# A change to a kernel

A Trainium2 kernel in Tile for eight cores. Each change is traced through the code before it is run; then its result is given, and at the end why.

## The inputs

From the reference program:

~~~python
kernel_name = 'mk_adj_preln_d2_adj_r2_2d1a14'
~~~

The reference program's inputs, by name, type and shape, before any split over the cores:

~~~text
x: bfloat16 [2048, 512]
adj: bfloat16 [2048, 2048]
L0_gnn_W_seq: bfloat16 [512, 512]
L0_gnn_a1: bfloat16 [32]
L0_gnn_a2: bfloat16 [32]
L0_gnn_W_out: bfloat16 [512, 512]
L0_gnn_b_out: bfloat16 [512]
L1_gnn_W: bfloat16 [8, 512, 64]
L1_gnn_a1: bfloat16 [8, 64]
L1_gnn_a2: bfloat16 [8, 64]
L1_gnn_W1: bfloat16 [256, 512]
L1_gnn_b1: bfloat16 [256]
L1_gnn_W2: bfloat16 [128, 256]
L1_gnn_b2: bfloat16 [128]
L1_gnn_W3: bfloat16 [256, 128]
L1_gnn_b3: bfloat16 [256]
L1_gnn_W4: bfloat16 [512, 256]
L1_gnn_b4: bfloat16 [512]
~~~

## The kernel

This version passes the check below. Parts that the changes do not touch are left out, as marked.

~~~python
from contextlib import ExitStack
import concourse.bass as bass
from concourse import mybir
from concourse.replica_groups import get_cc_xor_peer_info
BF = mybir.dt.bfloat16
F16 = mybir.dt.float16
F32 = mybir.dt.float32
U32 = mybir.dt.uint32
AL = mybir.AluOpType
AF = mybir.ActivationFunctionType
AX = mybir.AxisListType
N = 2048
D = 512
NC = 8
CL = 50.0
ALPHA = 0.2
ET = 5
EC = ET * 128
ZC = 80
NS0, NS1 = 32, 8
C0, C1 = NS0 * 8, NS1 * 8
CC = C0 + C1
def input_shard_spec():
    return {}
def kernel(tc, ins, outs):
    nc = tc.nc
    out = outs[0]
    pid = nc.sync.partition_id()
    with ExitStack() as st:
        cp = st.enter_context(tc.tile_pool(name="const", bufs=1))
        wk = st.enter_context(tc.tile_pool(name="work", bufs=2))
        pp = st.enter_context(tc.tile_pool(name="ptile", bufs=3))
        dp = st.enter_context(tc.tile_pool(name="dram", bufs=1, space=bass.MemoryType.DRAM))
        ps = st.enter_context(tc.tile_pool(name="ps", bufs=2, space=bass.MemoryType.PSUM))
        pb = st.enter_context(tc.tile_pool(name="pb", bufs=6, space=bass.MemoryType.PSUM))
        ET_ = mybir.EngineType
        st.enter_context(tc.manual_schedule(engines={ET_.SP, ET_.DVE, ET_.Activation, ET_.PE, ET_.Pool}))
        def big(shape, name, dt=F32):
            return pb.tile(shape, dt, tag="big", name=name)
        def sml(shape, name, dt=F32):
            return ps.tile(shape, dt, tag="ps", name=name)
        wseq = cp.tile([128, 4, D], BF, name="wseq")
        nc.scalar.dma_start(wseq[:], ins["L0_gnn_W_seq"][:, :].rearrange("(k p) d -> p k d", p=128))
        xs = cp.tile([128, 2, D], BF, name="xs")
        xv = ins["x"][:, :].rearrange("(t p c) d -> c p t d", t=2, c=NC)[bass.ds(pid, 1)].squeeze(0)
        nc.sync.dma_start(xs[:], xv)
        ar0 = cp.tile([128, 2, 32], BF, name="ar0")
        nc.scalar.dma_start(ar0[:, 0], ins["L0_gnn_a1"][:].partition_broadcast(128))
        nc.scalar.dma_start(ar0[:, 1], ins["L0_gnn_a2"][:].partition_broadcast(128))
        anat = cp.tile([128, 2, N], BF, name="anat")
        av = ins["adj"][:, :].rearrange("(t p c) j -> c p t j", t=2, c=NC)[bass.ds(pid, 1)].squeeze(0)
        for t in range(2):
            nc.sync.dma_start(anat[:, t], av[:, t])
        ac1 = cp.tile([128, 4, 2], BF, name="ac1")
        w1l = cp.tile([128, 4, 8, 64], BF, name="w1l")
        wout = cp.tile([128, 4, D], BF, name="wout")
        W1n = cp.tile([128, 2, 512], BF, name="W1n")
        W2n = cp.tile([128, 1, 256], BF, name="W2n")
        W3n = cp.tile([128, 2, 128], BF, name="W3n")
        W4n = cp.tile([128, 4, 256], BF, name="W4n")
        bor = cp.tile([1, 512], BF, name="bor")
        b4b = cp.tile([128, 512], BF, name="b4b")
        bcb = cp.tile([128, 5], BF, name="bcb")
        def late_loads():
            nc.gpsimd.memset(w1l[0:1, 0, 0, 0:1], 0.0)
            for k in range(4):
                nc.sync.dma_start(w1l[:, k], ins["L1_gnn_W"][:, k * 128:(k + 1) * 128, :].rearrange("h p d -> p h d"))
            with nc.allow_non_contiguous_dma(reason="column layout"):
                for s, nm in enumerate(("L1_gnn_a1", "L1_gnn_a2")):
                    nc.sync.dma_start(ac1[:, :, s], ins[nm][:, :].flatten().rearrange("(k p) -> p k", p=128))
                for nm, o, n in (("L1_gnn_b1", 0, 2), ("L1_gnn_b2", 2, 1), ("L1_gnn_b3", 3, 2)):
                    nc.sync.dma_start(bcb[:, o:o + n], ins[nm][:].rearrange("(k p) -> p k", p=128))
        def later_loads():
            nc.sync.dma_start(wout[:], ins["L0_gnn_W_out"][:, :].rearrange("(k p) d -> p k d", p=128))
            nc.sync.dma_start(bor[:], ins["L0_gnn_b_out"][:].unsqueeze(0))
            nc.sync.dma_start(W1n[:], ins["L1_gnn_W1"][:, :].rearrange("(t p) k -> p t k", p=128))
            nc.sync.dma_start(W2n[:, 0], ins["L1_gnn_W2"][:, :])
            nc.sync.dma_start(W3n[:], ins["L1_gnn_W3"][:, :].rearrange("(t p) k -> p t k", p=128))
            nc.sync.dma_start(W4n[:], ins["L1_gnn_W4"][:, :].rearrange("(t p) k -> p t k", p=128))
            nc.sync.dma_start(b4b[:], ins["L1_gnn_b4"][:].partition_broadcast(128))
        def iota(dst, pattern, base=0, cm=0):
            nc.gpsimd.iota(dst, pattern=pattern, base=base, channel_multiplier=cm, allow_small_or_imprecise_dtypes=True)
        def blkdiag(H, name):
            dh = D // H
            m = wk.tile([128, 4, H], BF, tag="bm" + name, name=name, bufs=1)
            nc.gpsimd.memset(m[:], 1.0)
            nc.gpsimd.affine_select(out=m[:], in_=m[:], compare_op=AL.is_ge, fill=0.0, base=0, pattern=[[128, 4], [-dh, H]], channel_multiplier=1)
            nc.gpsimd.affine_select(out=m[:], in_=m[:], compare_op=AL.is_ge, fill=0.0, base=dh - 1, pattern=[[-128, 4], [dh, H]], channel_multiplier=-1)
            return m
        def warm(n):
            dps = sml([128, 512], "dps")
            for _ in range(n):
                nc.tensor.matmul(dps[:], lhsT=dum[:, 0:128], rhs=dum[:], start=True, stop=True)
        def tr4(src, name="pt", pool=None):
            pt = (pool or sml)([128, 4, 128], name, BF)
            for k in range(4):
                nc.tensor.transpose(pt[:, k], src[:, k * 128:(k + 1) * 128], ident[:])
            return pt
        def copy(eng, dst, src):
            if eng is nc.scalar:
                eng.copy(dst, src)
            else:
                eng.tensor_copy(dst, src)
        def fold_t(W, k, eng, pool=None):
            pt = tr4(W[:, k], pool=pool)
            wt = wk.tile([128, 4, 128], BF, tag="wt", name="wt", bufs=4)
            copy(eng, wt[:], pt[:])
            return wt
        def fold_m(pw, wt, bl, k):
            for o in range(4):
                nc.tensor.matmul(pw[:, k], lhsT=wt[:, o], rhs=bl[:, o].rearrange("p s h -> p (s h)"), start=(o == 0), stop=(o == 3))
        def fold_out(pw, H, name):
            wa = cp.tile([128, 4, 2, 2 * H], BF, name=name)
            nc.scalar.copy(wa[:, :, 0], pw[:])
            nc.vector.tensor_tensor(wa[:, :, 1], pw[:], wa[:, :, 0], AL.subtract)
            return wa
        def rstd(var, name):
            rs = cp.tile([128, 1], F32, name=name)
            ve = wk.tile([128, 1], F32, tag="ve", name="ve")
            nc.gpsimd.tensor_scalar(ve[:], var, 1e-5, None, AL.add)
            nc.gpsimd.tensor_tensor(rs[:], ve[:], mhalf[:], AL.pow)
            return rs
        def stats(src):
            bst = wk.tile([128, 6], F32, tag="bst", name="bst")
            nc.vector.bn_stats(bst[:], src)
            mv = wk.tile([128, 2], F32, tag="bmv", name="bmv")
            nc.vector.bn_aggr(mv[:], bst[:])
            return mv
        def proj(hT, W, wa, t, H):
            sl = slice(t * 128, (t + 1) * 128)
            psc = sml([128, 2 * H], "psc")
            for k in range(4):
                for s in range(2):
                    nc.tensor.matmul(psc[:], lhsT=hT[:, k, sl], rhs=wa[:, k, s], start=(k == 0 and s == 0), stop=(k == 3 and s == 1))
            pv = big([128, D], "pv")
            for k in range(4):
                nc.tensor.matmul(pv[:], lhsT=hT[:, k, sl], rhs=W[:, k], start=(k == 0), stop=(k == 3))
            return psc, pv
        def payload(pay, rr, pr, rs, t, H):
            psc, pv = pr
            dh = D // H
            HW = H * (dh + 1)
            sc = wk.tile([128, 32], F32, tag="sc", name="sc")
            nc.vector.tensor_scalar(sc[:, 0:2 * H], psc[:], rs[:], None, AL.mult)
            cl = wk.tile([128, 32], F32, tag="cl", name="cl")
            nc.vector.tensor_scalar(cl[:, 0:2 * H], sc[:, 0:2 * H], CL, -CL, AL.min, AL.max)
            vf = pay[:, HW - H:HW]
            nc.scalar.activation(vf, cl[:, H:2 * H], AF.Exp, scale=ALPHA)
            nc.scalar.activation(pay[:, HW:HW + 2 * H].rearrange("p (h u) -> p h u", u=2), cl[:, H:2 * H].unsqueeze(2).to_broadcast([128, H, 2]), AF.Exp, scale=1 - ALPHA)
            nc.scalar.activation(rr[:, t], cl[:, 0:H], AF.Exp, scale=-(1 - ALPHA))
            nc.vector.scalar_tensor_tensor(pay[:, 0:D].rearrange("p (d h) -> p h d", h=H), pv[:].rearrange("p (h d) -> p h d", h=H), rs[:], vf.unsqueeze(2).to_broadcast([128, H, dh]), AL.mult, AL.mult)
        def coll(outs_, n):
            return tc.collective(replica_groups=[list(range(NC))], shared_outs=outs_, sems=n)
        def send(cc, i, dst, src):
            cc.remote_dma_broadcast_einops(dst, src, remote_sem=cc.sems[i], repeat="R p f -> S R p f" if dst.shape[0] == NC else "R p f -> S p R f")
        PW0 = 33 * 16 + 32
        PW1 = 65 * 8 + 16
        ident = cp.tile([128, 128], BF, name="ident")
        nc.gpsimd.memset(ident[:], 0.0)
        nc.gpsimd.affine_select(out=ident[:], in_=ident[:], compare_op=AL.not_equal, fill=1.0, base=0, pattern=[[-1, 128]], channel_multiplier=1)
        m0 = blkdiag(16, "m0")
        dum = cp.tile([128, 512], BF, name="dum")
        nc.vector.memset(dum[:], 0.0)
        ones = cp.tile([128, 256], BF, name="ones")
        nc.vector.memset(ones[:], 1.0)
        mhalf = cp.tile([128, 1], F32, name="mhalf")
        nc.vector.memset(mhalf[:], -0.5)
        wrm = cp.tile([1, 1], F32, name="wrm")
        nc.scalar.activation(wrm[:], ones[0:1, 0:1], AF.Exp)
        warm(8)
        dmask = wk.tile([128, 32], BF, tag="dmask", name="dmask", bufs=1)
        with nc.allow_low_precision("sum of a one-hot row"):
            nc.vector.tensor_reduce(dmask[:], ident[:].rearrange("p (q d) -> p d q", q=4), AX.X, AL.add)
        am = wk.tile([128, 2, 32], BF, tag="am", name="am", bufs=1)
        nc.vector.tensor_tensor(am[:], ar0[:], dmask[:].unsqueeze(1).to_broadcast([128, 2, 32]), AL.mult)
        ac0 = cp.tile([128, 2], F32, name="ac0")
        nc.vector.tensor_reduce(ac0[:], am[:], AX.X, AL.add)
        bl0 = cp.tile([128, 4, 2, 16], BF, name="bl0")
        for s in range(2):
            nc.vector.tensor_scalar(bl0[:, :, s], m0[:], ac0[:, s:s + 1], None, AL.mult)
        tri = cp.tile([128, 128], F32, name="tri")
        nc.gpsimd.memset(tri[:], 1.0)
        nc.gpsimd.affine_select(out=tri[:], in_=tri[:], compare_op=AL.is_gt, fill=0.0, base=0, pattern=[[1, 128]], channel_multiplier=-1)
        iotam = cp.tile([128, 128], BF, name="iotam")
        iota(iotam[:].rearrange("p (a b) -> p a b", a=2), [[0, 2], [1, 64]])
        iotax = cp.tile([128, 128], BF, name="iotax")
        iota(iotax[:].rearrange("p (a b) -> p a b", a=8), [[0, 8], [1, 16]], base=64)
        ev0 = [cp.tile([128, NC, PW0], BF, name=f"ev0{t}") for t in range(2)]
        cctx = coll([e[:] for e in ev0], 2)
        cc = cctx.__enter__()
        hT0 = cp.tile([128, 4, 256], BF, name="hT0")
        wts = [fold_t(wseq, k, nc.vector if k == 0 else nc.scalar, big) for k in range(4)]
        rs0, hrs = [], []
        for t in range(2):
            mv = stats(xs[:, t])
            hr = wk.tile([128, D], BF, tag="hr", name="hr")
            nc.vector.tensor_scalar(hr[:], xs[:, t], mv[:, 0:1], 0.0, AL.subtract, AL.max)
            rs0.append(rstd(mv[:, 1:2], f"rs0{t}"))
            warm(1)
            pth = tr4(hr)
# ... lines 201 to 207 left out
        wa0 = cp.tile([128, 4, 2, 32], BF, name="wa0")
        nc.scalar.copy(wa0[:, :, 0], pw[:])
        nc.vector.tensor_tensor(wa0[:, :, 1], pw[:], wa0[:, :, 0], AL.subtract)
        nc.scalar.copy(hT0[:, :, 128:256], pth[:])
        warm(1)
        keyrow = cp.tile([128, N], F16, name="keyrow")
        iota(keyrow[:].rearrange("p (m c) -> p m c", c=NC), [[1, 256], [256, NC]], base=1)
        r0 = cp.tile([128, 2, 16], BF, name="r0")
        tab0 = dp.tile([N, PW0], BF, name="tab0")
        prj = [proj(hT0, wseq, wa0, t, 16) for t in range(2)]
        for t in range(2):
            pay = cp.tile([128, PW0], BF, name=f"pay0{t}")
            payload(pay, r0, prj[t], rs0[t], t, 16)
            send(cc, t, ev0[t][:], pay[:])
        for t in range(2):
            cc.wait_inc(cc.sems[t], 16, acquire=[ev0[t][:]])
        cctx.__exit__(None, None, None)
        late_loads()
        for t in range(2):
            nc.sync.dma_start(tab0[:].rearrange("(r t p) w -> t p r w", t=2, p=128)[t], ev0[t][:])
        later_loads()
        m8 = cp.tile([128, 8], F32, name="m8")
        nc.gpsimd.memset(m8[:], 1.0)
        nc.gpsimd.affine_select(out=m8[:], in_=m8[:], compare_op=AL.is_ge, fill=0.0, base=0, pattern=[[-16, 8]], channel_multiplier=1)
        nc.gpsimd.affine_select(out=m8[:], in_=m8[:], compare_op=AL.is_ge, fill=0.0, base=15, pattern=[[16, 8]], channel_multiplier=-1)
        iotae = cp.tile([128, EC], F16, name="iotae")
        iota(iotae[:], [[1, EC]])
        iotap1 = cp.tile([128, ET], F32, name="iotap1")
        iota(iotap1[:], [[128, ET]], base=1, cm=1)
        zer = cp.tile([128, CC], F16, name="zer")
        nc.gpsimd.memset(zer[:], 0.0)
        xm1 = cp.tile([128, 2, D], F32, name="xm1")
        for t in range(2):
            nc.gpsimd.tensor_scalar(xm1[:, t], xs[:, t], -1.0, None, AL.add)
        Obf = cp.tile([128, 33, 16], BF, name="Obf")
        nc.gpsimd.memset(Obf[:], 0.0)
        Obx = cp.tile([128, 33, 16], BF, name="Obx")
        bcf = cp.tile([128, 5], F32, name="bcf")
        nc.gpsimd.tensor_copy(bcf[:], bcb[:])
        m1 = blkdiag(8, "m1")
        bl1 = cp.tile([128, 4, 2, 8], BF, name="bl1")
        for s in range(2):
            nc.gpsimd.tensor_tensor(bl1[:, :, s], m1[:], ac1[:, :, s:s + 1].to_broadcast([128, 4, 8]), AL.mult)
        deg = cp.tile([128, 2], F32, name="deg")
        for t in range(2):
            dj = wk.tile([128, N], BF, tag="dj", name="dj", bufs=1)
            nc.scalar.activation(dj[:], anat[:, t], AF.Copy, accum_out=deg[:, t:t + 1])
        cand = cp.tile([128, CC], F16, name="cand")
        key0 = cp.tile([128, N], F16, name="key0")
        nc.vector.tensor_tensor(key0[:], anat[:, 0], keyrow[:], AL.mult)
        for s in range(NS0):
            nc.vector.max(cand[:, s * 8:(s + 1) * 8], key0[:].rearrange("p (k s) -> p s k", s=NS0)[:, s])
        z = cp.tile([128, 2], F32, name="z")
        nc.vector.tensor_scalar(z[:], deg[:], 0.0, None, AL.is_equal)
        zn = cp.tile([128, 1], F32, name="zn")
        nc.vector.tensor_tensor(zn[:], z[:, 0:1], z[:, 1:2], AL.add)
        pzo = sml([128, 1], "pzo")
        nc.tensor.matmul(pzo[:], lhsT=tri[:], rhs=zn[:], start=True, stop=True)
        key1 = cp.tile([128, N], F16, name="key1")
        nc.vector.tensor_tensor(key1[:], anat[:, 1], keyrow[:], AL.mult)
        zoff = cp.tile([128, 2], F32, name="zoff")
        nc.vector.tensor_copy(zoff[:, 0:1], pzo[:])
        nc.vector.tensor_tensor(zoff[:, 1:2], pzo[:], z[:, 0:1], AL.add)
        Zm = cp.tile([128, 2, 128], BF, name="Zm")
        Zx = cp.tile([128, 2, 128], BF, name="Zx")
        for t in range(2):
            nc.vector.tensor_scalar(Zm[:, t], iotam[:], zoff[:, t:t + 1], z[:, t:t + 1], AL.is_equal, AL.mult)
            nc.vector.tensor_scalar(Zx[:, t], iotax[:], zoff[:, t:t + 1], z[:, t:t + 1], AL.is_equal, AL.mult)
        rzb = cp.tile([128, 16 * ZC], BF, name="rzb")
# ... lines 277 to 285 left out
        ZT = cp.tile([128, 2, 2, 128], BF, name="ZT")
# ... lines 287 to 291 left out
        zd = cp.tile([128, 2, 2], BF, name="zd")
        nc.vector.tensor_copy(zd[:], z[:].unsqueeze(2).to_broadcast([128, 2, 2]))
        zT2 = cp.tile([2, 2, 128], BF, name="zT2")
# ... lines 295 to 303 left out
        def chunk_p(jc):
            t, c = jc // 8, jc % 8
            ev = ev0[t]
            P = pp.tile([128, 16 * ZC], BF, tag="P", name="P")
            pd = ev[:, c, 528:560].rearrange("p (h u) -> p h u", u=2).unsqueeze(2)
            for lo, n in ((0, 64), (1024, 16)):
                sl = slice(lo, lo + 16 * n)
                nc.vector.tensor_tensor(P[:, sl].rearrange("p (h y u) -> p h y u", h=16, u=2), rzb[:, sl].rearrange("p (h y u) -> p h y u", h=16, u=2), pd.to_broadcast([128, 16, n // 2, 2]), AL.max)
            Ps[jc] = P
        def chunk_m(jc):
            t, c = jc // 8, jc % 8
            P = Ps[jc]
            vv = ev0[t][:, c, 0:528].rearrange("p (d h) -> p h d", h=16)
            for b in range(8):
                nc.tensor.matmul(Om[b // 4][:, b % 4], lhsT=P[:, 128 * b:128 * b + 128], rhs=vv[:, 2 * b:2 * b + 2], start=(jc == 0 and b % 4 == 0), stop=(jc == 15), skip_group_check=True)
            for b in range(2):
                nc.tensor.matmul(Ox[b][:], lhsT=P[:, 1024 + 128 * b:1152 + 128 * b], rhs=vv[:, 8 * b:8 * b + 8], start=(jc == 0), stop=(jc == 15))
        def chunk(jc):
            chunk_p(jc)
            chunk_m(jc)
        nz = cp.tile([128, CC], F16, name="nz")
        nc.vector.tensor_scalar(nz[:], cand[:], 0.0, None, AL.is_gt)
        cs = cp.tile([128, CC], F16, name="cs")
        nc.vector.tensor_tensor_scan(cs[:], nz[:], zer[:], 0.0, AL.add, AL.add)
        cnt = cp.tile([128, 1], F32, name="cnt")
# ... lines 329 to 331 left out
        csnz = cp.tile([128, CC], F16, name="csnz")
        nc.vector.tensor_tensor(csnz[:], cs[:], nz[:], AL.mult)
        chunk(0)
        off = cp.tile([128, 2], F32, name="off")
        nc.vector.tensor_copy(off[:, 0:1], poff[:])
        nc.vector.tensor_tensor(off[:, 1:2], poff[:], cnt[:], AL.add)
        ra = wk.tile([128, EC], F16, tag="ra", name="ra", bufs=1)
        nc.vector.tensor_scalar(ra[:], iotae[:], off[:, 0:1], None, AL.is_ge)
        offc = cp.tile([128, 2], F16, name="offc")
        nc.vector.tensor_copy(offc[:, 0:1], off[:, 0:1])
        nc.vector.tensor_copy(offc[:, 1:2], cs[:, C0 - 1:C0])
        REh = cp.tile([128, EC], F16, name="REh")
        nc.vector.scalar_tensor_tensor(REh[:], iotae[:], off[:, 1:2], ra[:], AL.is_lt, AL.mult)
        RE = cp.tile([128, EC], BF, name="RE")
        nc.gpsimd.tensor_copy(RE[:], REh[:])
        ids = cp.tile([128, ET], F32, name="ids")
        S = cp.tile([128, ET, 2, 128], BF, name="S")
        te = cp.tile([128, 2, ET], F32, name="te")
        idx = cp.tile([128, ET], U32, name="idx")
        rank = cp.tile([128, ET], F32, name="rank")
# ... lines 352 to 355 left out
        def gmat(k):
            Rk = REh[:, k * 128:(k + 1) * 128]
            pool = sml if k % 2 else big
            g1 = pool([128, CC], "g1")
            nc.tensor.matmul(g1[:], lhsT=Rk, rhs=csnz[:], start=True, stop=True)
            g2 = pool([128, CC], "g2")
            nc.tensor.matmul(g2[:], lhsT=Rk, rhs=cand[:], start=True, stop=True)
            g2s = wk.tile([128, CC], F32, tag="g2s", name="g2s")
            nc.scalar.copy(g2s[:], g2[:])
            gs[k] = g1, g2s
        def gid(k):
            g1, g2s = gs[k]
            junk = wk.tile([128, CC], F32, tag="junk", name="junk", bufs=1)
            nc.vector.scalar_tensor_tensor(junk[:], g1[:], rank[:, k:k + 1], g2s[:], AL.is_equal, AL.mult, accum_out=ids[:, k:k + 1])
# ... lines 370 to 387 left out
        def edge_r(rr, H, name):
            pr = sml([128, ET, 2 * H], "pre")
            for k in range(ET):
                nc.tensor.matmul(pr[:, k], lhsT=RE[:, k * 128:(k + 1) * 128], rhs=rr[:].rearrange("p t h -> p (t h)"), start=True, stop=True)
            re2 = wk.tile([128, 2, ET, 16], F32, tag="re2", name="re2", bufs=1)
            for t in range(2):
                nc.vector.tensor_tensor(re2[:, t, :, 0:H], pr[:, :, t * H:(t + 1) * H], te[:, t].unsqueeze(2).to_broadcast([128, ET, H]), AL.mult)
            re = cp.tile([128, ET, H], BF, name=name)
            nc.vector.tensor_tensor(re[:], re2[:, 0, :, 0:H], re2[:, 1, :, 0:H], AL.add)
            return re
        def gather(table, PW):
            gts = []
            for k in range(ET):
                gt = wk.tile([128, PW0], BF, tag="gt", name="gt", bufs=ET)
                nc.gpsimd.indirect_dma_start(out=gt[:, 0:PW], out_offset=None, in_=table, in_offset=bass.IndirectOffsetOnAxis(ap=idx[:, k:k + 1], axis=0))
                gts.append(gt)
            return gts
        def edges(gts, re, H, num, first=False, mid=None):
            dh = D // H
            HW = H * (dh + 1)
            for k in range(ET):
                if mid is not None and k == ET - 1:
                    mid()
                gt = gts[k]
                w = wk.tile([128, 16], BF, tag="w", name="w", bufs=3)
                nc.vector.tensor_tensor(w[:, 0:H], re[:, k], gt[:, HW:HW + 2 * H:2], AL.max)
                wv = wk.tile([128, 528], BF, tag="wv", name="wv", bufs=4)
                nc.vector.tensor_tensor(wv[:, 0:HW].rearrange("p (d h) -> p d h", h=H), gt[:, 0:HW].rearrange("p (d h) -> p d h", h=H), w[:, 0:H].unsqueeze(1).to_broadcast([128, dh + 1, H]), AL.mult)
                for t in range(2):
                    nc.tensor.matmul(num[t][0][:, 0:272], lhsT=S[:, k, t], rhs=wv[:, 0:272], start=(first and k == 0), stop=(k == ET - 1))
                    nc.tensor.matmul(num[t][1][:, 0:HW - 272], lhsT=S[:, k, t], rhs=wv[:, 272:HW], start=(first and k == 0), stop=(k == ET - 1))
        def normalise(num, H, dst):
            dh = D // H
            d0 = 272 // H
            nB = H * (dh + 1) - 272
            rc = wk.tile([128, 16], F32, tag="rc", name="rc")
            nc.vector.tensor_scalar(rc[:, 0:H], num[1][:, nB - H:nB], 1e-30, None, AL.max)
            rd = wk.tile([128, 16], F32, tag="rd", name="rd")
            nc.vector.reciprocal(rd[:, 0:H], rc[:, 0:H])
            dv = dst[:].rearrange("p (h d) -> p d h", h=H)
            for u, (lo, n) in enumerate(((0, d0), (d0, dh - d0))):
                nc.vector.tensor_tensor(dv[:, lo:lo + n], num[u][:, 0:n * H].rearrange("p (d h) -> p d h", h=H), rd[:, 0:H].unsqueeze(1).to_broadcast([128, n, H]), AL.mult)
        gts0 = gather(tab0[:], PW0)
        oall = [cp.tile([128, NC - 1, D], BF, name=f"oall{t}") for t in range(2)]
        for t in range(2):
            nc.gpsimd.memset(oall[t][:], 0.0)
        tab1 = dp.tile([N, PW1], BF, name="tab1")
        tv1 = tab1[:].rearrange("(r t p) w -> t r p w", t=2, p=128)
        mall = cp.tile([128, NC, 8], BF, name="mall")
        cctx = coll([tv1[0], tv1[1], mall[:]], 3)
        cc = cctx.__enter__()
        chunk(5)
        re0 = edge_r(r0, 16, "re0")
        chunk(6)
        def wT(src, nt, nk, name):
            dst = cp.tile([128, nk, nt * 128], BF, name=name)
            for t in range(nt):
                pt = sml([128, nk, 128], "pt", BF)
                for k in range(nk):
                    nc.tensor.transpose(pt[:, k], src[:, t, k * 128:(k + 1) * 128], ident[:])
                nc.scalar.copy(dst[:, :, t * 128:(t + 1) * 128], pt[:])
            return dst
        for k in range(ET):
            pt = sml([128, 128], "pt2", BF)
            nc.tensor.transpose(pt[:], RE[:, k * 128:(k + 1) * 128], ident[:])
            for t in range(2):
                nc.scalar.mul(S[:, k, t], pt[:], te[:, t, k:k + 1])
            chunk(7 + k)
        w1f = w1l[:].rearrange("p k h d -> p k (h d)")
        wts = []
        wts.append(fold_t(w1f, 0, nc.scalar))
        wts.append(fold_t(w1f, 1, nc.scalar))
        chunk(12)
        wts.append(fold_t(w1f, 2, nc.scalar))
        wts.append(fold_t(w1f, 3, nc.scalar))
        chunk(13)
        pw = sml([128, 4, 16], "pw")
        for k in range(4):
            fold_m(pw, wts[k], bl1, k)
# ... lines 467 to 471 left out
        for u in range(2):
            for hh in range(2):
                pp_ = slice(hh * 64, hh * 64 + 64)
                nc.scalar.copy(Obv[pp_, :, 4 * u:4 * u + 4, hh].rearrange("p d b -> p b d"), Om[u][pp_, :, hh * 33:(hh + 1) * 33])
        for u in range(2):
            nc.vector.tensor_tensor(Obx[:, :, 8 * u:8 * u + 8].rearrange("p d h -> p h d"), Ox[u][:], m8[:].unsqueeze(2).to_broadcast([128, 8, 33]), AL.mult)
        num0 = [[big([128, 272], "num") for _ in range(2)] for _ in range(2)]
        for t in range(2):
            for u, (lo, hi) in enumerate(((0, 272), (272, 528))):
                nc.tensor.matmul(num0[t][u][:, 0:hi - lo], lhsT=ZT[:, 0, t], rhs=Obf[:].rearrange("p d h -> p (d h)")[:, lo:hi], start=True, stop=False)
                nc.tensor.matmul(num0[t][u][:, 0:hi - lo], lhsT=ZT[:, 1, t], rhs=Obx[:].rearrange("p d h -> p (d h)")[:, lo:hi], start=False, stop=False)
        edges(gts0, re0, 16, num0)
        hidT = cp.tile([128, 4, 256], BF, name="hidT")
        x1 = cp.tile([128, 2, D], F32, name="x1")
        hT1 = cp.tile([128, 4, 256], BF, name="hT1")
        rs1, hr1 = [], []
        warm(4)
        for t in range(2):
            hid = wk.tile([128, D], BF, tag="hr", name="hid")
            normalise(num0[t], 16, hid)
            pth = tr4(hid)
            nc.scalar.copy(hidT[:, :, t * 128:(t + 1) * 128], pth[:])
            warm(1)
        pos, exs, t1s = [], [], []
        for t in range(2):
            po = big([128, D], "po")
            nc.tensor.matmul(po[:], lhsT=ones[0:1, 0:128], rhs=bor[:], start=True, stop=False)
            for k in range(4):
                nc.tensor.matmul(po[:], lhsT=hidT[:, k, t * 128:(t + 1) * 128], rhs=wout[:, k], start=False, stop=(k == 3))
            ng = wk.tile([128, D], F32, tag="ng", name="ng")
            nc.scalar.activation(ng[:], po[:], AF.Relu, scale=-1.0)
            ex = wk.tile([128, D], F32, tag="ex", name="ex")
            nc.scalar.activation(ex[:], ng[:], AF.Exp, scale=-1.0)
            t1 = wk.tile([128, D], F32, tag="t1", name="t1")
# ... lines 506 to 508 left out
            if t == 0:
                sm0 = wk.tile([128, 1], F32, tag="sm", name="sm")
                nc.vector.scalar_tensor_tensor(x1[:, 0], t1[:], 0.0, ex[:], AL.add, AL.add, accum_out=sm0[:])
        for t in range(2):
            if t == 0:
                sm = sm0
            else:
                sm = wk.tile([128, 1], F32, tag="sm", name="sm")
                nc.vector.scalar_tensor_tensor(x1[:, 1], t1s[1][:], 0.0, exs[1][:], AL.add, AL.add, accum_out=sm[:])
            mn = wk.tile([128, 1], F32, tag="mn", name="mn")
            nc.vector.tensor_scalar(mn[:], sm[:], 1.0 / D, None, AL.mult)
            mm = wk.tile([128, 1], F32, tag="mm", name="mm")
            nc.vector.tensor_scalar(mm[:], sm[:], -1.0 / D, None, AL.mult)
            hr = cp.tile([128, D], BF, name=f"hr1{t}")
            nc.vector.tensor_scalar(hr[:], x1[:, t], mn[:], 0.0, AL.subtract, AL.max)
            hr1.append(hr)
            warm(2)
            sq = wk.tile([128, D], F32, tag="ng", name="sq")
            va = wk.tile([128, 1], F32, tag="va", name="va")
            nc.scalar.activation(sq[:], x1[:, t], AF.Square, bias=mm[:], accum_out=va[:])
            rs = cp.tile([128, 1], F32, name=f"rs1{t}")
            ve = wk.tile([128, 1], F32, tag="ve", name="ve")
            nc.gpsimd.tensor_scalar(ve[:], va[:], 1.0 / D, 1e-5, AL.mult, AL.add)
            nc.gpsimd.tensor_tensor(rs[:], ve[:], mhalf[:], AL.pow)
            rs1.append(rs)
            pth = tr4(hr)
            nc.vector.tensor_copy(hT1[:, :, t * 128:(t + 1) * 128], pth[:])
        r1 = cp.tile([128, 2, 8], BF, name="r1")
        prj = [proj(hT1, w1f, wa1, t, 8) for t in range(2)]
        for t in range(2):
            pay = cp.tile([128, PW1], BF, name=f"pay1{t}")
            payload(pay, r1, prj[t], rs1[t], t, 8)
            send(cc, t, tv1[t], pay[:])
        rhs_ = []
        for t in range(2):
            rh = wk.tile([128, 2], BF, tag="rh", name="rh")
            nc.vector.tensor_copy(rh[:, 0:1], rs1[t][:])
            nc.vector.tensor_tensor(rh[:, 1:2], rs1[t][:], rh[:, 0:1], AL.subtract)
            rhs_.append(rh)
        pm = sml([128, 4, 2], "pm")
        for k in range(4):
            for t in range(2):
                nc.tensor.matmul(pm[:, k], lhsT=hr1[t][:, k * 128:(k + 1) * 128], rhs=rhs_[t][:], start=(t == 0), stop=(t == 1))
        hs = cp.tile([128, 4], F32, name="hs")
        nc.vector.tensor_reduce(hs[:], pm[:], AX.X, AL.add)
        pay2 = cp.tile([128, 2, 4], BF, name="pay2")
        nc.vector.tensor_copy(pay2[:, 0], hs[:])
        nc.vector.tensor_tensor(pay2[:, 1], hs[:], pay2[:, 0], AL.subtract)
        send(cc, 2, mall[:], pay2[:].rearrange("p s g -> p (s g)"))
        for t in range(2):
            cc.wait_inc(cc.sems[t], 16, acquire=[tv1[t]])
        cc.wait_inc(cc.sems[2], 16, acquire=[mall[:]])
        cctx.__exit__(None, None, None)
        re1 = edge_r(r1, 8, "re1")
        W1T = wT(W1n, 2, 4, "W1T")
        W2T = wT(W2n, 1, 2, "W2T")
# ... lines 565 to 568 left out
        x1b = cp.tile([128, 2, D], F32, name="x1b")
        for t in range(2):
            nc.gpsimd.tensor_tensor(x1b[:, t], x1[:, t], b4b[:], AL.add)
        cctx = coll([e[:] for e in oall], 2)
        cc = cctx.__enter__()
        msum = cp.tile([128, 4], F32, name="msum")
        nc.vector.tensor_reduce(msum[:], mall[:].rearrange("p r (s g) -> p g r s", s=2), AX.XY, AL.add)
        mhl = cp.tile([128, 4, 2], BF, name="mhl")
        nc.vector.tensor_scalar(mhl[:, :, 0], msum[:], 1.0 / N, None, AL.mult)
        nc.vector.scalar_tensor_tensor(mhl[:, :, 1], msum[:], 1.0 / N, mhl[:, :, 0], AL.mult, AL.subtract)
        pmr = sml([2, D], "pmr")
        for k in range(4):
            nc.tensor.matmul(pmr[:], lhsT=mhl[:, k], rhs=w1f[:, k], start=(k == 0), stop=(k == 3))
        mrow = cp.tile([2, 520], BF, name="mrow")
        nc.vector.memset(mrow[:, 512:520], 0.5)
        nc.scalar.copy(mrow[:, 0:512].rearrange("p (d h) -> p h d", h=8), pmr[:].rearrange("p (h d) -> p h d", h=8))
        num1 = [[big([128, 272], "num") for _ in range(2)] for _ in range(2)]
        def mean_rows():
            for t in range(2):
                nc.tensor.matmul(num1[t][0][:], lhsT=zT2[:, t], rhs=mrow[:, 0:272], start=False, stop=False)
                nc.tensor.matmul(num1[t][1][:, 0:248], lhsT=zT2[:, t], rhs=mrow[:, 272:520], start=False, stop=False)
        edges(gts1, re1, 8, num1, first=True, mid=mean_rows)
        warm(6)
        encT = cp.tile([128, 4, 256], BF, name="encT")
        hvs, exs = [], []
        for t in range(2):
            hv = wk.tile([128, D], F32, tag="t1", name="hv")
            normalise(num1[t], 8, hv)
            ng = wk.tile([128, D], F32, tag="ng", name="ng")
            nc.scalar.activation(ng[:], hv[:], AF.Relu, scale=-1.0)
            ex = wk.tile([128, D], F32, tag="ex", name="ex")
# ... lines 600 to 602 left out
        def enc(t):
            en = wk.tile([128, D], BF, tag="hr", name="en")
            nc.vector.scalar_tensor_tensor(en[:], exs[t][:], -1.0, hvs[t][:], AL.add, AL.max)
            pth = tr4(en)
            nc.scalar.copy(encT[:, :, t * 128:(t + 1) * 128], pth[:])
        def ffn(wt, src, nk, m_tiles, bo, y, t):
            sl = slice(t * 128, (t + 1) * 128)
            for m in range(m_tiles):
                py = sml([128, 128], "py")
                for k in range(nk):
                    nc.tensor.matmul(py[:], lhsT=wt[:, k, m * 128:(m + 1) * 128], rhs=src[:, k, sl], start=(k == 0), stop=(k == nk - 1))
                if m == 0:
                    nc.scalar.activation(y[:, m, sl], py[:], AF.Relu, bias=bcf[:, bo + m:bo + m + 1])
                else:
                    nc.vector.tensor_scalar(y[:, m, sl], py[:], bcf[:, bo + m:bo + m + 1], 0.0, AL.add, AL.max)
        y1 = cp.tile([128, 2, 256], BF, name="y1")
        y2 = cp.tile([128, 1, 256], BF, name="y2")
        y3 = cp.tile([128, 2, 256], BF, name="y3")
        ob = cp.tile([128, 2, D], BF, name="ob")
# ... lines 622 to 630 left out
        for t in range(2):
# ... lines 632 to 634 left out
            for k in range(2):
                nc.tensor.matmul(py[:], lhsT=y3[:, k, t * 128:(t + 1) * 128], rhs=W4T[:, k], start=(k == 0), stop=(k == 1))
            nc.vector.tensor_tensor(ob[:, t], py[:], x1b[:, t], AL.add)
        for arm in tc.SwitchCoreId([mybir.EngineType.Pool]):
            rank_ = arm.logical % NC
            if rank_:
                to = get_cc_xor_peer_info(arm.logical, rank_, node_id_4=arm.node_id_4)
                for t in range(2):
                    cc.remote_dma(oall[t][:, rank_ - 1], ob[:, t], remote_sem=cc.sems[t], pid=to.peer_pid, routing_id=to.peer_routing_id, dma_engine_mask=to.peer_dma_mask)
            else:
                cc.wait_entry_barrier(synchronizes=[oall[0][:]])
                n = sum(bin(get_cc_xor_peer_info(arm.logical + r, r, node_id_4=arm.node_id_4).peer_dma_mask).count("1") for r in range(1, NC))
                for t in range(2):
                    cc.wait_inc(cc.sems[t], n, acquire=[oall[t][:]])
        cctx.__exit__(None, None, None)
        for t in range(2):
            nc.sync.dma_start(ov[t][:, 0:1], ob[:, t:t + 1])
        for t in range(2):
            nc.sync.dma_start(ov[t][:, 1:NC], oall[t][:])
~~~

## The check

Each version is built for the chip and then run in the instruction-level simulator with its race detector on. The run must end, and the outputs must be finite and agree with the reference within bounds. A version can fail by a data race, a semaphore race, a deadlock, NaN or inf, wrong values, a read of memory that it has not written, or a refusal by the build. The simulator fills memory that was never written with NaN and refuses most reads of bytes that still belong to an earlier tile. Tile gives a tile its slot at its first write; tiles of one tag take their slots in the order in which the code first writes them, while other ready work may be reordered; a deadlock over slots is found when the kernel is built.

## Change 1, to the kernel above

~~~diff
--- before.py
+++ after.py
@@ -20,12 +20,183 @@
 NS0, NS1 = 32, 8
 C0, C1 = NS0 * 8, NS1 * 8
 CC = C0 + C1
+def dense(tc, ins, out):
+    nc = tc.nc
+    with ExitStack() as st:
+        cp = st.enter_context(tc.tile_pool(name="dc", bufs=1))
+        wk = st.enter_context(tc.tile_pool(name="dw", bufs=1))
+        dp = st.enter_context(tc.tile_pool(name="dd", bufs=1, space=bass.MemoryType.DRAM))
+        ps = st.enter_context(tc.tile_pool(name="dps", bufs=2, space=bass.MemoryType.PSUM))
+        identf = cp.tile([128, 128], F32, name="didf")
+        nc.gpsimd.memset(identf[:], 0.0)
+        nc.gpsimd.affine_select(out=identf[:], in_=identf[:], compare_op=AL.not_equal, fill=1.0, base=0, pattern=[[-1, 128]], channel_multiplier=1)
+        ident = cp.tile([128, 128], BF, name="did")
+        nc.vector.tensor_copy(ident[:], identf[:])
+        mh = cp.tile([128, 1], F32, name="dmh")
+        nc.vector.memset(mh[:], -0.5)
+        x1D = dp.tile([N, D], F32, name="dx1")
+        def transposed(src, n):
+            dst = wk.tile([128, n, 128], BF, tag=f"tr{n}", name="dtr", bufs=2)
+            for g in range(0, n, 4):
+                m = min(4, n - g)
+                pt = ps.tile([128, 4, 128], BF, tag="tp", name="dtp")
+                for k in range(m):
+                    nc.tensor.transpose(pt[:, k], src[:, (g + k) * 128:(g + k + 1) * 128], ident[:])
+                nc.scalar.copy(dst[:, g:g + m], pt[:, 0:m])
+            return dst
+        def weights_t(nm, nt, nk):
+            dst = cp.tile([128, nk, nt * 128], BF, name="dwT" + nm)
+            for t in range(nt):
+                w = wk.tile([128, nk * 128], BF, tag=f"wl{nk}", name="dwl")
+                nc.sync.dma_start(w[:], ins["L1_gnn_" + nm][t * 128:(t + 1) * 128, :])
+                nc.vector.tensor_copy(dst[:, :, t * 128:(t + 1) * 128], transposed(w, nk)[:])
+            return dst
+        def elu(dst, src):
+            ng = wk.tile([128, D], F32, tag="ng", name="dng")
+            nc.vector.tensor_scalar(ng[:], src, 0.0, None, AL.min)
+            nc.scalar.activation(ng[:], ng[:], AF.Exp)
+            nc.vector.scalar_tensor_tensor(dst, ng[:], -1.0, src, AL.add, AL.max)
+        wout = cp.tile([128, 4, D], BF, name="dwout")
+        nc.sync.dma_start(wout[:], ins["L0_gnn_W_out"][:, :].rearrange("(k p) d -> p k d", p=128))
+        bo = cp.tile([128, D], BF, name="dbo")
+        nc.sync.dma_start(bo[:], ins["L0_gnn_b_out"][:].partition_broadcast(128))
+        b4 = cp.tile([128, D], BF, name="db4")
+        nc.sync.dma_start(b4[:], ins["L1_gnn_b4"][:].partition_broadcast(128))
+        WT = [weights_t("W1", 2, 4), weights_t("W2", 1, 2), weights_t("W3", 2, 1), weights_t("W4", 4, 2)]
+        bcb = cp.tile([128, 5], BF, name="dbcb")
+        with nc.allow_non_contiguous_dma(reason="column layout"):
+            for nm, o, n in (("b1", 0, 2), ("b2", 2, 1), ("b3", 3, 2)):
+                nc.sync.dma_start(bcb[:, o:o + n], ins["L1_gnn_" + nm][:].rearrange("(k p) -> p k", p=128))
+        bc = cp.tile([128, 5], F32, name="dbc")
+        nc.vector.tensor_copy(bc[:], bcb[:])
+        for layer, H in ((0, 16), (1, 8)):
+            dh = D // H
+            xin, xdt = (ins["x"], BF) if layer == 0 else (x1D, F32)
+            W = cp.tile([128, 4, D], BF, name=f"dW{layer}")
+            ar = cp.tile([128, 2, D], BF, name=f"dar{layer}")
+            for k in range(4):
+                sl = slice(k * 128, (k + 1) * 128)
+                if layer == 0:
+                    nc.sync.dma_start(W[:, k], ins["L0_gnn_W_seq"][sl, :])
+                else:
+                    nc.sync.dma_start(W[:, k].rearrange("p (h d) -> p h d", h=8), ins["L1_gnn_W"][:, sl, :].rearrange("h p d -> p h d"))
+            for s, nm in enumerate(("a1", "a2")):
+                if layer == 0:
+                    for h in range(16):
+                        nc.sync.dma_start(ar[:, s, h * 32:(h + 1) * 32], ins["L0_gnn_" + nm][:].partition_broadcast(128))
+                else:
+                    nc.sync.dma_start(ar[:, s], ins["L1_gnn_" + nm][:, :].flatten().partition_broadcast(128))
+            aD = dp.tile([N, H], F32, name=f"da{layer}")
+            bD = dp.tile([H, N], F32, name=f"db{layer}")
+            vD = dp.tile([N, D], BF, name=f"dv{layer}")
+            with tc.For_i(0, N, 128) as i:
+                xt = wk.tile([128, D], xdt, tag=f"xt{layer}", name="dxt")
+                nc.sync.dma_start(xt[:], xin[bass.ds(i, 128), :])
+                bst = wk.tile([128, 6], F32, tag="bst", name="dbst")
+                nc.vector.bn_stats(bst[:], xt[:])
+                mv = wk.tile([128, 2], F32, tag="mv", name="dmv")
+                nc.vector.bn_aggr(mv[:], bst[:])
+                rs = wk.tile([128, 1], F32, tag="rs", name="drs")
+                nc.gpsimd.tensor_scalar(rs[:], mv[:, 1:2], 1e-5, None, AL.add)
+                nc.gpsimd.tensor_tensor(rs[:], rs[:], mh[:], AL.pow)
+                hf = wk.tile([128, D], F32, tag="hf", name="dhf")
+                nc.vector.tensor_scalar(hf[:], xt[:], mv[:, 0:1], rs[:], AL.subtract, AL.mult)
+                h = wk.tile([128, D], BF, tag="hb", name="dh")
+                nc.vector.tensor_scalar(h[:], hf[:], 0.0, None, AL.max)
+                hT = transposed(h, 4)
+                pv = ps.tile([128, D], F32, tag="pv", name="dpv")
+                for k in range(4):
+                    nc.tensor.matmul(pv[:], lhsT=hT[:, k], rhs=W[:, k], start=(k == 0), stop=(k == 3))
+                v = wk.tile([128, D], BF, tag="vb", name="dvb")
+                nc.scalar.copy(v[:], pv[:])
+                nc.sync.dma_start(vD[bass.ds(i, 128), :], v[:])
+                sc = wk.tile([128, 2, H], F32, tag=f"sc{layer}", name="dsc")
+                for s in range(2):
+                    pr = wk.tile([128, D], F32, tag="hf", name="dpr")
+                    nc.vector.tensor_tensor(pr[:], pv[:], ar[:, s], AL.mult)
+                    nc.vector.tensor_reduce(sc[:, s], pr[:].rearrange("p (h d) -> p h d", h=H), AX.X, AL.add)
+                nc.sync.dma_start(aD[bass.ds(i, 128), :], sc[:, 0])
+                pbT = ps.tile([H, 128], F32, tag="po", name="dpbT")
+                nc.tensor.transpose(pbT[:], sc[:, 1], identf[:])
+                bT = wk.tile([H, 128], F32, tag=f"bT{layer}", name="dbT")
+                nc.vector.tensor_copy(bT[:], pbT[:])
+                nc.sync.dma_start(bD[:, bass.ds(i, 128)], bT[:])
+            V = cp.tile([128, 16, D], BF, name=f"dV{layer}")
+            nc.sync.dma_start(V[:], vD[:].rearrange("(j p) d -> p j d", p=128))
+            with tc.For_i(0, N, 128) as i:
+                adj = wk.tile([128, N], BF, tag="adj", name="dadj")
+                nc.sync.dma_start(adj[:], ins["adj"][bass.ds(i, 128), :])
+                at = wk.tile([128, H], F32, tag=f"at{layer}", name="dat")
+                nc.sync.dma_start(at[:], aD[bass.ds(i, 128), :])
+                xt = wk.tile([128, D], xdt, tag=f"xt{layer}", name="dxt")
+                nc.sync.dma_start(xt[:], xin[bass.ds(i, 128), :])
+                md = wk.tile([128, N], F32, tag="md", name="dmd")
+                if layer == 0:
+                    nc.vector.tensor_scalar(md[:], adj[:], -1.0, 65500.0, AL.add, AL.mult)
+                else:
+                    nc.vector.tensor_scalar(adj[:], adj[:], 0.0, None, AL.is_gt)
+                    nc.vector.tensor_scalar(md[:], adj[:], -1.0, 9000000000000000.0, AL.add, AL.mult)
+                hid = wk.tile([128, D], F32, tag="hid", name="dhid")
+                for h in range(H):
+                    s_ = wk.tile([128, N], F32, tag="s", name="ds")
+                    nc.sync.dma_start(s_[:], bD[h, :].partition_broadcast(128))
+                    nc.vector.tensor_scalar(s_[:], s_[:], at[:, h:h + 1], None, AL.add)
+                    nc.vector.scalar_tensor_tensor(s_[:], s_[:], ALPHA, s_[:], AL.mult, AL.max)
+                    if layer == 1:
+                        nc.vector.tensor_tensor(s_[:], s_[:], adj[:], AL.mult)
+                    nc.vector.tensor_tensor(s_[:], s_[:], md[:], AL.add)
+                    mx = wk.tile([128, 1], F32, tag="mx", name="dmx")
+                    nc.vector.tensor_reduce(mx[:], s_[:], AX.X, AL.max, negate=True)
+                    p = wk.tile([128, N], BF, tag="p", name="dp")
+                    sm = wk.tile([128, 1], F32, tag="sm", name="dsm")
+                    nc.scalar.activation(p[:], s_[:], AF.Exp, bias=mx[:], accum_out=sm[:])
+                    pT = transposed(p, 16)
+                    po = ps.tile([128, dh], F32, tag="po", name="dpo")
+                    for j in range(16):
+                        nc.tensor.matmul(po[:], lhsT=pT[:, j], rhs=V[:, j, h * dh:(h + 1) * dh], start=(j == 0), stop=(j == 15))
+                    rc = wk.tile([128, 1], F32, tag="rc", name="drc")
+                    nc.vector.reciprocal(rc[:], sm[:])
+                    nc.vector.tensor_scalar(hid[:, h * dh:(h + 1) * dh], po[:], rc[:], None, AL.mult)
+                hb = wk.tile([128, D], BF, tag="hb", name="dhb")
+                if layer == 0:
+                    nc.vector.tensor_copy(hb[:], hid[:])
+                    hT = transposed(hb, 4)
+                    pv = ps.tile([128, D], F32, tag="pv", name="dpv")
+                    for k in range(4):
+                        nc.tensor.matmul(pv[:], lhsT=hT[:, k], rhs=wout[:, k], start=(k == 0), stop=(k == 3))
+                    nc.vector.tensor_tensor(hid[:], pv[:], bo[:], AL.add)
+                    el = wk.tile([128, D], F32, tag="hf", name="del")
+                    elu(el[:], hid[:])
+                    nc.vector.tensor_tensor(el[:], el[:], xt[:], AL.add)
+                    nc.sync.dma_start(x1D[bass.ds(i, 128), :], el[:])
+                else:
+                    elu(hb[:], hid[:])
+                    y = transposed(hb, 4)
+                    for u, (nk, nm, o) in enumerate(((4, 2, 0), (2, 1, 2), (1, 2, 3))):
+                        z = wk.tile([128, nm, 128], BF, tag=f"y{u}", name="dy")
+                        for m in range(nm):
+                            py = ps.tile([128, 128], F32, tag="po", name="dpy")
+                            for k in range(nk):
+                                nc.tensor.matmul(py[:], lhsT=WT[u][:, k, m * 128:(m + 1) * 128], rhs=y[:, k], start=(k == 0), stop=(k == nk - 1))
+                            nc.vector.tensor_scalar(z[:, m], py[:], bc[:, o + m:o + m + 1], 0.0, AL.add, AL.max)
+                        y = z
+                    pv = ps.tile([128, D], F32, tag="pv", name="dpv")
+                    for k in range(2):
+                        nc.tensor.matmul(pv[:], lhsT=y[:, k], rhs=WT[3][:, k], start=(k == 0), stop=(k == 1))
+                    el = wk.tile([128, D], F32, tag="hf", name="del")
+                    nc.vector.tensor_tensor(el[:], pv[:], b4[:], AL.add)
+                    ob = wk.tile([128, D], BF, tag="vb", name="dob")
+                    nc.vector.tensor_tensor(ob[:], el[:], xt[:], AL.add)
+                    nc.sync.dma_start(out[bass.ds(i, 128), :], ob[:])
 def input_shard_spec():
     return {}
 def kernel(tc, ins, outs):
     nc = tc.nc
     out = outs[0]
     pid = nc.sync.partition_id()
+    fp = tc.tile_pool(name="flag", bufs=1)
+    fpool = fp.__enter__()
+    flag = fpool.tile([1, 1], mybir.dt.int32, name="flag")
     with ExitStack() as st:
         cp = st.enter_context(tc.tile_pool(name="const", bufs=1))
         wk = st.enter_context(tc.tile_pool(name="work", bufs=2))
@@ -136,6 +307,10 @@
             for k in range(4):
                 nc.tensor.matmul(pv[:], lhsT=hT[:, k, sl], rhs=W[:, k], start=(k == 0), stop=(k == 3))
             return psc, pv
+        fl = cp.tile([128, 56], F32, name="fl")
+        def clamped(sc, cl, t, H):
+            o = 32 + t * 8 if H == 8 else t * 16
+            nc.gpsimd.tensor_tensor(fl[:, o:o + H], sc[:, H:2 * H], cl[:, H:2 * H], AL.subtract)
         def payload(pay, rr, pr, rs, t, H):
             psc, pv = pr
             dh = D // H
@@ -149,6 +324,7 @@
             nc.scalar.activation(pay[:, HW:HW + 2 * H].rearrange("p (h u) -> p h u", u=2), cl[:, H:2 * H].unsqueeze(2).to_broadcast([128, H, 2]), AF.Exp, scale=1 - ALPHA)
             nc.scalar.activation(rr[:, t], cl[:, 0:H], AF.Exp, scale=-(1 - ALPHA))
             nc.vector.scalar_tensor_tensor(pay[:, 0:D].rearrange("p (d h) -> p h d", h=H), pv[:].rearrange("p (h d) -> p h d", h=H), rs[:], vf.unsqueeze(2).to_broadcast([128, H, dh]), AL.mult, AL.mult)
+            return sc, cl
         def coll(outs_, n):
             return tc.collective(replica_groups=[list(range(NC))], shared_outs=outs_, sems=n)
         def send(cc, i, dst, src):
@@ -214,11 +390,14 @@
         iota(keyrow[:].rearrange("p (m c) -> p m c", c=NC), [[1, 256], [256, NC]], base=1)
         r0 = cp.tile([128, 2, 16], BF, name="r0")
         tab0 = dp.tile([N, PW0], BF, name="tab0")
+        scl = []
         prj = [proj(hT0, wseq, wa0, t, 16) for t in range(2)]
         for t in range(2):
             pay = cp.tile([128, PW0], BF, name=f"pay0{t}")
-            payload(pay, r0, prj[t], rs0[t], t, 16)
+            scl.append(payload(pay, r0, prj[t], rs0[t], t, 16))
             send(cc, t, ev0[t][:], pay[:])
+        for t in range(2):
+            clamped(*scl[t], t, 16)
         for t in range(2):
             cc.wait_inc(cc.sems[t], 16, acquire=[ev0[t][:]])
         cctx.__exit__(None, None, None)
@@ -252,6 +431,7 @@
         for t in range(2):
             dj = wk.tile([128, N], BF, tag="dj", name="dj", bufs=1)
             nc.scalar.activation(dj[:], anat[:, t], AF.Copy, accum_out=deg[:, t:t + 1])
+        deq = cp.tile([128, 2], F32, name="deq")
         cand = cp.tile([128, CC], F16, name="cand")
         key0 = cp.tile([128, N], F16, name="key0")
         nc.vector.tensor_tensor(key0[:], anat[:, 0], keyrow[:], AL.mult)
@@ -433,7 +613,9 @@
             nc.gpsimd.memset(oall[t][:], 0.0)
         tab1 = dp.tile([N, PW1], BF, name="tab1")
         tv1 = tab1[:].rearrange("(r t p) w -> t r p w", t=2, p=128)
-        mall = cp.tile([128, NC, 8], BF, name="mall")
+        mall = cp.tile([128, NC, 10], BF, name="mall")
+        pay2 = cp.tile([128, 10], BF, name="pay2")
+        nc.gpsimd.memset(pay2[:], 0.0)
         cctx = coll([tv1[0], tv1[1], mall[:]], 3)
         cc = cctx.__enter__()
         chunk(5)
@@ -453,6 +635,9 @@
             for t in range(2):
                 nc.scalar.mul(S[:, k, t], pt[:], te[:, t, k:k + 1])
             chunk(7 + k)
+        for t in range(2):
+            dj = wk.tile([128, N], BF, tag="dj", name="dj", bufs=1)
+            nc.scalar.activation(dj[:], anat[:, t], AF.Square, accum_out=deq[:, t:t + 1])
         w1f = w1l[:].rearrange("p k h d -> p k (h d)")
         wts = []
         wts.append(fold_t(w1f, 0, nc.scalar))
@@ -481,6 +666,16 @@
                 nc.tensor.matmul(num0[t][u][:, 0:hi - lo], lhsT=ZT[:, 0, t], rhs=Obf[:].rearrange("p d h -> p (d h)")[:, lo:hi], start=True, stop=False)
                 nc.tensor.matmul(num0[t][u][:, 0:hi - lo], lhsT=ZT[:, 1, t], rhs=Obx[:].rearrange("p d h -> p (d h)")[:, lo:hi], start=False, stop=False)
         edges(gts0, re0, 16, num0)
+        fs = cp.tile([128, 4], F32, name="fs")
+        fa = cp.tile([128, 1], F32, name="fa")
+        nc.gpsimd.tensor_tensor(fs[:, 0:1], deg[:, 0:1], deg[:, 1:2], AL.add)
+        nc.gpsimd.tensor_tensor(fs[:, 1:2], deq[:, 0:1], deq[:, 1:2], AL.add)
+        nc.gpsimd.tensor_tensor(fs[:, 2:3], zoff[:, 1:2], z[:, 1:2], AL.add)
+        for u in range(2):
+            nc.gpsimd.tensor_tensor(fl[:, 48 + u:49 + u], fs[:, u:u + 1], cnt[:], AL.subtract)
+        nc.gpsimd.tensor_scalar(fl[:, 50:51], fs[:, 2:3], -float(ZC), 0.0, AL.add, AL.max)
+        nc.gpsimd.tensor_scalar(fl[:, 51:52], off[:, 1:2], -float(EC), 0.0, AL.add, AL.max)
+        nc.gpsimd.memset(fl[:, 52:56], 0.0)
         hidT = cp.tile([128, 4, 256], BF, name="hidT")
         x1 = cp.tile([128, 2, D], F32, name="x1")
         hT1 = cp.tile([128, 4, 256], BF, name="hT1")
@@ -537,7 +732,7 @@
         prj = [proj(hT1, w1f, wa1, t, 8) for t in range(2)]
         for t in range(2):
             pay = cp.tile([128, PW1], BF, name=f"pay1{t}")
-            payload(pay, r1, prj[t], rs1[t], t, 8)
+            scl.append(payload(pay, r1, prj[t], rs1[t], t, 8))
             send(cc, t, tv1[t], pay[:])
         rhs_ = []
         for t in range(2):
@@ -551,10 +746,14 @@
                 nc.tensor.matmul(pm[:, k], lhsT=hr1[t][:, k * 128:(k + 1) * 128], rhs=rhs_[t][:], start=(t == 0), stop=(t == 1))
         hs = cp.tile([128, 4], F32, name="hs")
         nc.vector.tensor_reduce(hs[:], pm[:], AX.X, AL.add)
-        pay2 = cp.tile([128, 2, 4], BF, name="pay2")
-        nc.vector.tensor_copy(pay2[:, 0], hs[:])
-        nc.vector.tensor_tensor(pay2[:, 1], hs[:], pay2[:, 0], AL.subtract)
-        send(cc, 2, mall[:], pay2[:].rearrange("p s g -> p (s g)"))
+        nc.vector.tensor_copy(pay2[:, 0:4], hs[:])
+        nc.vector.tensor_tensor(pay2[:, 4:8], hs[:], pay2[:, 0:4], AL.subtract)
+        for t in range(2):
+            clamped(*scl[2 + t], t, 8)
+        fj = wk.tile([128, 56], F32, tag="fj", name="fj")
+        nc.vector.tensor_scalar(fj[:], fl[:], 0.0, 0.0, AL.not_equal, AL.add, accum_out=fa[:])
+        nc.vector.tensor_copy(pay2[:, 8:9], fa[:])
+        send(cc, 2, mall[:], pay2[:])
         for t in range(2):
             cc.wait_inc(cc.sems[t], 16, acquire=[tv1[t]])
         cc.wait_inc(cc.sems[2], 16, acquire=[mall[:]])
@@ -572,7 +771,7 @@
         cctx = coll([e[:] for e in oall], 2)
         cc = cctx.__enter__()
         msum = cp.tile([128, 4], F32, name="msum")
-        nc.vector.tensor_reduce(msum[:], mall[:].rearrange("p r (s g) -> p g r s", s=2), AX.XY, AL.add)
+        nc.vector.tensor_reduce(msum[:], mall[:, :, 0:8].rearrange("p r (s g) -> p g r s", s=2), AX.XY, AL.add)
         mhl = cp.tile([128, 4, 2], BF, name="mhl")
         nc.vector.tensor_scalar(mhl[:, :, 0], msum[:], 1.0 / N, None, AL.mult)
         nc.vector.scalar_tensor_tensor(mhl[:, :, 1], msum[:], 1.0 / N, mhl[:, :, 0], AL.mult, AL.subtract)
@@ -651,3 +850,12 @@
             nc.sync.dma_start(ov[t][:, 0:1], ob[:, t:t + 1])
         for t in range(2):
             nc.sync.dma_start(ov[t][:, 1:NC], oall[t][:])
+        flr = cp.tile([128, 1], BF, name="flr")
+        nc.vector.tensor_reduce(flr[:], mall[:, :, 8], AX.X, AL.max)
+        pf = sml([1, 1], "pf")
+        nc.tensor.matmul(pf[:], lhsT=flr[:], rhs=ones[:, 0:1], start=True, stop=True)
+        nc.vector.tensor_scalar(flag[:], pf[:], 1.0, None, AL.min)
+    use = nc.values_load(flag[0:1, 0:1], min_val=0, max_val=1)
+    with tc.If(use > 0):
+        dense(tc, ins, out)
+    fp.__exit__(None, None, None)
~~~

### Trace

1. Hunks in order.
 - `dense`: a fallback with pools `dc`, `dw`, `dd`, `dps`, loops and DMAs.
 - Head of `kernel`: pool `flag` with a [1,1] int32 tile, opened before the stack.
 - `fl` [128,56] F32 and `clamped` on Pool; `payload` returns `sc, cl`.
 - Layer 0: `clamped` twice before the waits. New tile `deq`.
 - `mall` widened 8 to 10, `pay2` [128,10] zeroed early.
 - Two `AF.Square` passes into `dj` with `accum_out=deq`.
 - `fs`, `fa`, and columns 48..55 of `fl` on Pool.
 - Layer 1: `scl` appended, `pay2` filled by slices, `clamped`, `fj`, column 8, send.
 - `msum` reads `mall[:, :, 0:8]`.
 - Tail: `flr`, `pf`, `flag`, `values_load`, `tc.If`, `dense`.

2. Is every byte of `fl` written before `fj` reads it? In `o = 32 + t * 8 if H == 8 else t * 16` the conditional takes the whole sum. H=16 gives 0:16 and 16:32; H=8 gives 32:40 and 40:48. The u loop writes 48 and 49, then 50, 51 and 52:56. All 56 columns are covered. `fs` columns 0, 1, 2 are written and read; column 3 is neither.

3. Slots of `sc` and `cl`, tag depth 2 from `work`. Layer 0: t=0 takes slot 0, t=1 slot 1; the two `clamped` calls read them. `sc[:, H:2 * H]` and `cl[:, H:2 * H]` lie within the 0:2H that `payload` wrote. Layer 1 t=0 takes slot 0 again, after layer 0's `clamped(0)`; t=1 takes slot 1. The layer 1 `clamped` calls come after both payloads, and no third tile of these tags is written between. Could the slot wait form a cycle? The DVE write in layer 1 waits for a Pool subtract whose inputs are layer 0 data, so it is satisfied early.

4. Pool legality. Outside `dense`, the added Pool operations read `sc`, `cl`, `deg`, `deq`, `zoff`, `z`, `cnt`, `off` and `fs`, all SBUF tiles. The Trainium skill's PSUM page says GpSimd can never touch PSUM; `pzo` and `poff` are not used directly, and `zoff`/`off` are their SBUF copies. Adjacent Pool instructions such as `fs` then `fl[:, 48 + u...]` read the same partitions that they wrote, so each Q7 core meets only its own 16 partitions.

5. `dj` and `deq`. The tag has one slot and only ACT writes it: the deg passes, then the Square passes. Nobody reads `dj`, so each tile can be released after its writer. `deq[:, t:t + 1]` is written for t=0,1 before the Pool adds. `anat` sits in `const` and stays live.

6. Widened message. `pay2` is memset on Pool over all 10 columns before the collective. DVE then writes 0:4, 4:8 (reading 0:4) and 8:9; column 9 stays 0. `send` tests `dst.shape[0] == NC`: for `mall` that is 128, so the pattern is `R p f -> S p R f` with f=10, matching [128,8,10] and [128,10]. Each row is 20 bytes. The semaphore index 2 and its wait of 16 are unchanged. `(s g)` with s=2 divides the 8 columns of the new slice. Does `wait_inc` cover the wider tile? `acquire=[mall[:]]` names all of it.

7. Ordering around `send(cc, 2, ...)`. It now also depends on Pool's `clamped` and DVE's `fj`. Pool's queue before those holds payload sends and operations whose inputs are local, ahead of the waits in program order. No remote arrival is needed first, so no cross-core cycle arises.

8. Does the flag come out 0? Deg sums 0/1 entries; Square gives the same sum, exact in F32. `cnt` is formed in omitted lines, but `off[:, 1:2] = poff + cnt` as the end of a partition's edges fixes it as the count over both halves. A bucket with more than 8 entries would have lost edges in the passing kernel, so deg0+deg1 equals `cnt` on these inputs. `off` end at most 640 gives max(end-640,0)=0; zero rows at most 80 give 0. A clamp difference is 0 for scores within ±50. Each `not_equal` is then 0, and `fa` is 0.
 If a clamp on columns `H:2 * H` did fire, the dense path would run; that path is checked below.

9. Tail. `mall[:, :, 8]` is [128,8]; a max over X gives `flr` [128,1] BF. Would a BF output need the low-precision permission given to `dmask`? That block guards an add; a max of stored BF values selects one and accumulates nothing. `pf` is a [1,1] `ps` tile, BF operands with K=128, `start=True`. DVE writes min(pf,1) into int32 SBUF: 0. Every core holds all eight columns, so all branch alike.

10. Pool lifetimes. `flag` opened first and closes last; the stack closes before `values_load`, and manual scheduling ends with it. `dense` therefore opens its three PSUM tags × 2 = 6 banks after the former 8 are returned. Its SBUF sum is roughly 60 KiB constants plus about 50 KiB work, far below 208 KiB. The main growth is about 1 KiB.

11. Build of `dense`, built even if not taken. `weights_t`: W1 nt=2, nk=4 matches `L1_gnn_W1`'s [256,512]; W2 1,2; W3 2,1; W4 4,2 likewise. Transpose outputs share input dtype: BF into `dtp`, F32 `sc[:, 1]` into F32 `dpbT`. `tp` is 1024 bytes, `pv` 2048, `po` at most 512: one bank each. HWDGE DMAs keep dtype: `adj`, `x` and output BF, x1D F32, `bD` F32.
 Single slots: is a tag rewritten while its earlier tile is still needed? `hf` is consumed by `h` before `dpr`; s=0's product is reduced before s=1; `el` uses `hf` alone; `hb` feeds transposes before reuse; `y0..y2` have separate tags. In the head loop `s`, `mx`, `p`, `sm`, `rc` end within the trip. DVE takes at most one PSUM tensor per instruction: `pv`×`ar`, `pv`+`bo`, `pv`+`b4`. No slot cycle appears.

12. Output. The `ov` DMAs still write every row; `dense` adds writes to `out` only under `use > 0`.
 The numerics if taken: max-shifted softmax, `rc` over a positive sum, ELU as max(exp(min(x,0))-1, x). These are finite.

13. Weighing. The riskiest new access is `clamped` reading two-deep `sc`/`cl` tiles after both payloads; the placement of `clamped(*scl[2 + t], t, 8)` before any further tile of those tags closes it. The residual risk is a builder refusal of the BF max in the tail, or in the large branch (arguments such as `negate=True`, loops within `tc.If`), for which no printed line shows a violation. The forecast is a pass with the fallback not taken.

Verdict before the run: it passes the check (chance of passing: 77 in 100).

### Result

The version passed the check.

## Why change 1 passed

A near version read memory that it had not written, or went out of bounds:

~~~text
concourse.bass_interp.WorkerFailure: Worker process crashed during simulation: 1 (exit code 1), 2 (exit code 1), 3 (exit code 1), 4 (exit code 1), 5 (exit code 1), 6 (exit code 1), 7 (exit code 1), 8 (exit code 1)
Worker 1 raised RuntimeError: Attempt to read data for sbuf tensor deq_382 (id: 74) accessed memory that's uninitialized
(The other workers' errors are in this exception's `raised`, and on stderr.)
~~~

From that version to this one:

~~~diff
--- before.py
+++ after.py
@@ -617,14 +617,4 @@
         pay2 = cp.tile([128, 10], BF, name="pay2")
         nc.gpsimd.memset(pay2[:], 0.0)
-        fs = cp.tile([128, 4], F32, name="fs")
-        fa = cp.tile([128, 1], F32, name="fa")
-        nc.gpsimd.tensor_tensor(fs[:, 0:1], deg[:, 0:1], deg[:, 1:2], AL.add)
-        nc.gpsimd.tensor_tensor(fs[:, 1:2], deq[:, 0:1], deq[:, 1:2], AL.add)
-        nc.gpsimd.tensor_tensor(fs[:, 2:3], zoff[:, 1:2], z[:, 1:2], AL.add)
-        for u in range(2):
-            nc.gpsimd.tensor_tensor(fl[:, 48 + u:49 + u], fs[:, u:u + 1], cnt[:], AL.subtract)
-        nc.gpsimd.tensor_scalar(fl[:, 50:51], fs[:, 2:3], -float(ZC), 0.0, AL.add, AL.max)
-        nc.gpsimd.tensor_scalar(fl[:, 51:52], off[:, 1:2], -float(EC), 0.0, AL.add, AL.max)
-        nc.gpsimd.memset(fl[:, 52:56], 0.0)
         cctx = coll([tv1[0], tv1[1], mall[:]], 3)
         cc = cctx.__enter__()
@@ -677,4 +667,14 @@
                 nc.tensor.matmul(num0[t][u][:, 0:hi - lo], lhsT=ZT[:, 1, t], rhs=Obx[:].rearrange("p d h -> p (d h)")[:, lo:hi], start=False, stop=False)
         edges(gts0, re0, 16, num0)
+        fs = cp.tile([128, 4], F32, name="fs")
+        fa = cp.tile([128, 1], F32, name="fa")
+        nc.gpsimd.tensor_tensor(fs[:, 0:1], deg[:, 0:1], deg[:, 1:2], AL.add)
+        nc.gpsimd.tensor_tensor(fs[:, 1:2], deq[:, 0:1], deq[:, 1:2], AL.add)
+        nc.gpsimd.tensor_tensor(fs[:, 2:3], zoff[:, 1:2], z[:, 1:2], AL.add)
+        for u in range(2):
+            nc.gpsimd.tensor_tensor(fl[:, 48 + u:49 + u], fs[:, u:u + 1], cnt[:], AL.subtract)
+        nc.gpsimd.tensor_scalar(fl[:, 50:51], fs[:, 2:3], -float(ZC), 0.0, AL.add, AL.max)
+        nc.gpsimd.tensor_scalar(fl[:, 51:52], off[:, 1:2], -float(EC), 0.0, AL.add, AL.max)
+        nc.gpsimd.memset(fl[:, 52:56], 0.0)
         hidT = cp.tile([128, 4, 256], BF, name="hidT")
         x1 = cp.tile([128, 2, D], F32, name="x1")
~~~

The place that could most easily break is the `deq` read on Pool: `nc.gpsimd.tensor_tensor(fs[:, 1:2], deq[:, 0:1], deq[:, 1:2], AL.add)`. In the passing version this line stands after `edges(gts0, re0, 16, num0)`. Both `nc.scalar.activation(dj[:], anat[:, t], AF.Square, accum_out=deq[:, t:t + 1])` passes (t=0 and t=1) are written earlier, after the loop with `chunk(7 + k)`. Both columns therefore have a writer in the code before the add, and Tile can make Pool wait for ACT.

The near version had the same block directly after `nc.gpsimd.memset(pay2[:], 0.0)` and before `coll([tv1[0], tv1[1], mall[:]], 3)`. That is ahead of the Square passes, so no writer existed to wait for, and the read met memory filled as never written. The message names the tile: "sbuf tensor deq_382 ... accessed memory that's uninitialized". It names no instruction; this add is the only reader of `deq`.

The deciding rule comes from the code order and the message: in straight code, a read-after-write dependency that Tile draws by itself can only point to a write that the code has already issued. The block's other printed inputs, `deg`, `z`, `zoff` and `off`, are written earlier in both versions. A run on the chip: not run.

The trace in hindsight. Step 5 decided it: "`deq[:, t:t + 1]` is written for t=0,1 before the Pool adds", which is the order the near version lacked. Step 13 instead named `clamped` as the riskiest access.

Step 7 is false: "operations whose inputs are local" and "No remote arrival is needed first". Pool's `gather(tab0[:], PW0)` reads `tab0`, filled from `ev0`, which holds layer 0 rows sent by peers. That collective precedes this one, so no cycle follows.

Step 8's zero flag rests on unprinted inputs and the left-out `cnt` lines; step 12's row coverage rests on the left-out `ov`. The result settles that the build accepts the `dense` branch, but a correct output does not show which branch ran.

To carry over. When a change adds a statistics tile and a later block that sums it, find that tile's last writing line and confirm that it stands before the sum in program order, since Tile by itself adds no wait for a write issued afterwards.
